# A change to a kernel

A Trainium2 kernel in Tile for eight cores. Each change is traced through the code before it is run; then its result is given, and at the end why.

## The inputs

The reference program's inputs, by name, type and shape, before any split over the cores:

~~~text
x: bfloat16 [2, 128, 256, 256]
L0_conv_W_qkv: bfloat16 [384, 128]
L0_conv_W_out: bfloat16 [128, 128]
L0_conv_rel_height: bfloat16 [23, 32]
L0_conv_rel_width: bfloat16 [23, 32]
L1_conv_w1: bfloat16 [128, 128, 5, 1]
L1_conv_w3: bfloat16 [128, 1, 3, 1]
L1_conv_w4: bfloat16 [128, 3, 1, 8]
~~~

## The kernel

This version passes the check below.

~~~python
import numpy as np
from concourse import mybir, bass
from concourse.libnrt import ArmIdentity, get_dma_mask_from_physical
from concourse.kernels.custom_comms.mesh import tile_mesh_allgather_device
AF = mybir.ActivationFunctionType
OP = mybir.AluOpType
BF = mybir.dt.bfloat16
F32 = mybir.dt.float32
GRP = [list(range(8))]
LOG = {ArmIdentity(k, n=128).logical: ArmIdentity(k, n=128) for k in range(128)}
SCALE = 32 ** -0.5
NEG = -1e30
LIM = 2.0 ** 40
EPS = 1e-5
CORD = [(4, 2), (6, 4), (10, 4), (14, 4), (18, 4), (22, 4), (26, 4), (30, 4), (34, 4), (38, 4), (42, 4), (46, 4), (50, 4), (54, 4), (0, 4), (58, 4), (62, 2)]
NCH = len(CORD)
CW = 1024
def sub8(m):
    bits = [i for i in range(16) if m >> i & 1]
    if len(bits) > 8:
        bits = bits[::2]
    return sum(1 << i for i in bits[:8])
def input_shard_spec():
    return {}
def constants():
    fl = np.zeros((8, 128, 12), np.float32)
    for c in range(8):
        s = c % 4
        fl[c, :, 0] = s > 0
        fl[c, :, 1] = s < 3
        fl[c, :, 2] = s == 0
        fl[c, :, 3] = s == 3
        fl[c, :, 4:] = [(1 / 16 if k // 4 == c // 4 else 0.0) for k in range(8)]
    e = np.zeros((128, 4, 64), np.float32)
    bias = np.zeros((128, 2), np.float32)
    for h in range(4):
        for a in range(6):
            for b in range(10):
                e[32 * h + a, h, a * 10 + b] = 1
                e[32 * h + 6 + b, h, a * 10 + b] = 1
        e[32 * h + 16, h, 60:] = 1
        bias[32 * h + 16] = NEG
        bias[32 * h + 12:32 * h + 16, 0] = NEG
        bias[32 * h + 6:32 * h + 10, 1] = NEG
    blk = np.kron(np.eye(32), np.ones((4, 4))).astype(np.float32)
    return fl, e, bias, blk, np.eye(128, dtype=np.float32)
def kernel(tc, ins, outs):
    nc = tc.nc
    pid = nc.partition_id()
    x, out = ins["x"], outs[0]
    fl_d, e_d, bias_d, blk_d, id_d = [nc.inline_tensor(a, name=n) for a, n in zip(constants(), ("c_fl", "c_e", "c_bias", "c_blk", "c_id"))]
    drecv = nc.dram_tensor("drecv", [7, 8, 128, CW], BF)
    with tc.sbuf_pool(name="pers", bufs=1) as pers:
        xn = pers.tile([128, 68, 256], BF, name="xn")
        ident = pers.tile([128, 128], BF, name="ident")
        blk = pers.tile([128, 128], F32, name="blk")
        flags = pers.tile([128, 12], F32, name="flags")
        eps = pers.tile([128, 1], F32, name="eps")
        WcT = pers.tile([128, 7, 128], BF, name="WcT")
        CcT = pers.tile([128, 4, 128], BF, name="CcT")
        W4 = pers.tile([128, 3, 128], BF, name="W4")
        halo = pers.tile([128, 2, 768], BF, name="halo")
        st2 = pers.tile([128, 33, 6], F32, name="st2")
        nc.scalar.preload_act_table_set("natural_log_exp_and_others")
        nc.vector.memset(eps[:], EPS)
        nc.gpsimd.dma_start(out=flags[:], in_=fl_d[bass.ds(pid, 1), :, :].rearrange("a p f -> (a p) f"))
        nc.gpsimd.dma_start(out=blk[:], in_=blk_d[:, :])
        nc.gpsimd.dma_start(out=ident[:], in_=id_d[:, :])
        def group_stats(pool, psum, sb, tag):
            every = pool.tile([128, 8, 2], F32, name=f"every{tag}")
            tile_mesh_allgather_device(tc, every[:], sb[:], "R p f -> S p R f", replica_groups=GRP)
            w = pool.tile([128, 2, 8], F32, name=f"w{tag}")
            nc.vector.tensor_tensor(out=w[:], in0=every[:].rearrange("p r f -> p f r"),
                                    in1=flags[:, 4:12].unsqueeze(1).to_broadcast([128, 2, 8]), op=OP.mult)
            m2 = pool.tile([128, 2], F32, name=f"m2{tag}")
            nc.vector.tensor_reduce(out=m2[:], in_=w[:], axis=mybir.AxisListType.X, op=OP.add)
            nc.tensor.matmul(psum, lhsT=blk[:], rhs=m2[:], start=True, stop=True)
            mr = pool.tile([128, 2], F32, name=f"mr{tag}")
            ms = pool.tile([128, 2], F32, name=f"ms{tag}")
            nc.vector.tensor_copy(mr[:], psum)
            nc.vector.tensor_tensor(out=ms[:, 0:1], in0=mr[:, 0:1], in1=mr[:, 0:1], op=OP.mult)
            nc.vector.tensor_tensor(out=ms[:, 1:2], in0=mr[:, 1:2], in1=ms[:, 0:1], op=OP.subtract)
            nc.vector.tensor_scalar(out=ms[:, 1:2], in0=ms[:, 1:2], scalar1=0.0, scalar2=None, op0=OP.max)
            nc.scalar.activation(out=ms[:, 0:1], in_=ms[:, 1:2], func=AF.Ln, bias=eps[:], scale=1.0)
            nc.scalar.activation(out=mr[:, 1:2], in_=ms[:, 0:1], func=AF.Exp, scale=-0.5)
            return mr
        with tc.sbuf_pool(name="p1", bufs=1) as p1, tc.sbuf_pool(name="p1b", bufs=2) as p1b:
            b, s = pid // 4, pid % 4
            def rows(at, n):
                return x[bass.ds(b, 1), :, bass.ds(at, n), :].rearrange("b c h w -> c (b h) w")
            for i in range(8):
                nc.sync.dma_start(out=xn[:, 2 + 8 * i:10 + 8 * i], in_=rows(s * 64 + 8 * i, 8))
            nc.sync.dma_start(out=xn[:, 0:2], in_=rows((s * 64 + 254) % 256, 2))
            nc.sync.dma_start(out=xn[:, 66:68], in_=rows((s * 64 + 64) % 256, 2))
            Wqk = p1.tile([32, 4, 128], BF, name="Wqk")
            RT = p1.tile([32, 18], BF, name="RT")
            Wn = p1.tile([128, 4, 128], BF, name="Wn")
            w3n = p1.tile([128, 3], BF, name="w3n")
            w4n = p1.tile([128, 3, 8], BF, name="w4n")
            Eh = p1.tile([128, 4, 64], BF, name="Eh")
            bias = p1.tile([128, 2], F32, name="bias")
            wq = ins["L0_conv_W_qkv"]
            nc.scalar.dma_start(out=Wqk[:], in_=wq[0:128, :].rearrange("(h d) c -> d h c", h=4))
            nc.scalar.dma_start(out=Wn[:, 0:3], in_=wq[:, :].rearrange("(k o) c -> o k c", k=3))
            nc.scalar.dma_start(out=Wn[:, 3], in_=ins["L0_conv_W_out"][:, :])
            with nc.allow_non_contiguous_dma(reason="tiny table"):
                nc.scalar.dma_start(out=RT[:, 0:9], in_=ins["L0_conv_rel_height"][5:22:2, :].rearrange("r d -> d r"))
                nc.scalar.dma_start(out=RT[:, 9:18], in_=ins["L0_conv_rel_width"][5:22:2, :].rearrange("r d -> d r"))
            nc.gpsimd.dma_start(out=Eh[:], in_=e_d[:, :, :])
            nc.gpsimd.dma_start(out=bias[:], in_=bias_d[:, :])
            Tt = p1.tile([128, 4, 18], BF, name="Tt")
            LF = p1.tile([128, 2, 4, 4, 4, 32], BF, name="LF")
            WT = p1.tile([128, 4, 128], BF, name="WT")
            WoT = WT[:, 3]
            WvT = WT[:, 2]
            ones = p1.tile([128, 32], BF, name="ones")
            lnb = p1.tile([128, 1], F32, name="lnb")
            acc = p1.tile([128, 96], F32, name="acc")
            ok = p1.tile([128, 96], F32, name="ok")
            okm = p1.tile([128, 1], F32, name="okm")
            one1 = p1.tile([128, 1], F32, name="one1")
            bad = p1.tile([1, 1], mybir.dt.int32, name="bad")
            ones64 = p1.tile([128, 64], BF, name="ones64")
            nc.gpsimd.memset(one1[:], 1.0)
            nc.gpsimd.memset(ones64[:], 1.0)
            nc.gpsimd.memset(halo[:], 0.0)
            w1n = p1.tile([128, 128, 5], BF, name="w1n")
            w3f = p1.tile([128, 3], F32, name="w3f")
            w3g = p1.tile([128, 3], F32, name="w3g")
            w1k = p1.tile([128, 5, 128], BF, name="w1k")
            tap = p1.tile([128, 5, 128], BF, name="tap")
            Wcn = p1.tile([128, 7, 128], F32, name="Wcn")
            Wcb = p1.tile([128, 4, 128], BF, name="Wcb")
            Ccn = p1.tile([128, 4, 128], BF, name="Ccn")
            zt = [p1.tile([128, 12, 260], BF, name=f"zt{i}") for i in range(2)]
            zus = [p1.tile([128, 4, 16, 64], BF, name=f"zu{i}") for i in range(2)]
            kzs = [p1.tile([128, 4, 16, 64], BF, name=f"kz{i}") for i in range(2)]
            qbs = [p1.tile([128, 4, 2, 512], BF, name=f"qb{i}") for i in range(2)]
            zsave = p1.tile([128, 2, 256], BF, name="zsave")
            knat = p1.tile([128, 68, 260], BF, name="knat")
            nc.vector.memset(lnb[:], 2.0 ** -62)
            nc.vector.memset(ones[:], 1.0)
            nc.vector.memset(LF[:], 0.0)
            nc.gpsimd.memset(qbs[0][:], 0.0)
            nc.gpsimd.memset(qbs[1][:], 0.0)
            for z in zt + [knat]:
                nc.gpsimd.memset(z[:, :, 0:2], 0.0)
                nc.gpsimd.memset(z[:, :, 258:260], 0.0)
            for z in zus + kzs:
                nc.gpsimd.memset(z[:, :, :, 60:64], 0.0)
            with tc.psum_pool(name="pw", bufs=2) as pw, tc.sbuf_pool(name="prep", bufs=1) as prep:
                nc.scalar.dma_start(out=w1n[:], in_=ins["L1_conv_w1"].rearrange("o i k u -> o i (k u)"))
                nc.scalar.dma_start(out=w3n[:], in_=ins["L1_conv_w3"].rearrange("o i s u -> o (i s u)"))
                nc.scalar.dma_start(out=w4n[:], in_=ins["L1_conv_w4"].rearrange("c k u g -> c k (u g)"))
                share = [3, 3, 3, 2, 3, 3, 3, 2]
                NB = sum(share)
                st1 = prep.tile([128, NB, 6], F32, name="st1")
                sa = prep.tile([128, 8, 2], F32, name="sa")
                junk = prep.tile([128, 4, 256], BF, name="junk")
                k = 0
                for i, m in enumerate(share):
                    r0 = 2 + 8 * i
                    for u in range(m):
                        nc.vector.bn_stats(out=st1[:, k], in_=xn[:, r0 + 2 * u:r0 + 2 * u + 2].rearrange("p a b -> p (a b)"))
                        k += 1
                    nc.scalar.activation(out=junk[:, 0:8 - 2 * m], in_=xn[:, r0 + 2 * m:r0 + 8], func=AF.Copy, accum_out=sa[:, i, 0:1])
                    nc.scalar.activation(out=junk[:, 0:8 - 2 * m], in_=xn[:, r0 + 2 * m:r0 + 8], func=AF.Square, accum_out=sa[:, i, 1:2])
                ag = prep.tile([128, 2], F32, name="ag")
                sb = prep.tile([128, 2], F32, name="sb")
                s2 = prep.tile([128, 2], F32, name="s2")
                nc.vector.bn_aggr(out=ag[:], in_=st1[:])
                nc.vector.tensor_tensor(out=sb[:, 0:1], in0=ag[:, 0:1], in1=ag[:, 0:1], op=OP.mult)
                nc.vector.tensor_tensor(out=ag[:, 1:2], in0=ag[:, 1:2], in1=sb[:, 0:1], op=OP.add)
                nc.vector.tensor_reduce(out=s2[:], in_=sa[:].rearrange("p j f -> p f j"), axis=mybir.AxisListType.X, op=OP.add)
                nc.vector.tensor_scalar(out=s2[:], in0=s2[:], scalar1=1 / 16384, scalar2=None, op0=OP.mult)
                nc.vector.scalar_tensor_tensor(out=sb[:], in0=ag[:], scalar=NB / 32, in1=s2[:], op0=OP.mult, op1=OP.add)
                pst = pw.tile([128, 2], F32, name="pst")
                mr = group_stats(p1, pst[:], sb, "a")
                pt = pw.tile([128, 4, 128], F32, name="pt")
                for j in range(4):
                    nc.tensor.matmul(pt[:, j], lhsT=Wn[:, j], rhs=ident[:], start=True, stop=True, skip_group_check=True)
                nc.vector.tensor_scalar(out=WT[:, 0], in0=pt[:, 0], scalar1=SCALE, scalar2=None, op0=OP.mult)
                nc.vector.tensor_copy(WT[:, 1:4], pt[:, 1:4])
                pr = pw.tile([128, 4, 18], F32, name="pr")
                for h in range(4):
                    nc.tensor.matmul(pr[:, h], lhsT=Wqk[:, h], rhs=RT[:], start=True, stop=True, skip_group_check=True)
                nc.vector.tensor_scalar(out=Tt[:], in0=pr[:], scalar1=SCALE, scalar2=None, op0=OP.mult)
                for w in range(2):
                    for a in range(4):
                        nc.vector.tensor_copy(LF[:, w, a, :, :, 0:6], Tt[:, :, 3 - a:9 - a].unsqueeze(1).to_broadcast([128, 4, 4, 6]))
                        nc.vector.tensor_copy(LF[:, w, :, a, :, 6 + 4 * w:12 + 4 * w],
                                              Tt[:, :, 12 - a:18 - a].unsqueeze(1).to_broadcast([128, 4, 4, 6]))
            with tc.psum_pool(name="pj", bufs=3) as pj, tc.psum_pool(name="psS", bufs=3) as psS, tc.psum_pool(name="psO", bufs=1) as psO, \
                    tc.sbuf_pool(name="p3", bufs=3) as p3:
                order = [0, 7, 1, 2, 3, 4, 5, 6]
                krow0 = {0: 0, 7: 0, 1: 4, 2: 4, 3: 4, 4: 4, 5: 4, 6: 4}
                krow1 = {6: 8}
                Fs = {}
                Qs = {}
                def patch(t, base, st):
                    py, px = divmod(st, 2)
                    a = t[:, base + py, px:px + 1]
                    return bass.AP(a.tensor, a.offset, [a.ap[0], [16, 16], [520, 6], [2, 10]])
                def prep_steps(n):
                    wi = order[n]
                    z, zu, kz = zt[n % 2], zus[n % 2], kzs[n % 2]
                    def mkz():
                        lo, hi = (0 if n < 2 else 2), (10 if wi == 6 else 12)
                        if n >= 2:
                            nc.vector.tensor_copy(z[:, 0:2, 2:258], zt[n % 2 if n == 2 else 1 - n % 2][:, 8:10, 2:258])
                        if wi == 6:
                            nc.vector.tensor_copy(z[:, 10:12, 2:258], zsave[:])
                        nc.vector.tensor_scalar(out=z[:, lo:hi, 2:258], in0=xn[:, 8 * wi + lo:8 * wi + hi], scalar1=mr[:, 0:1], scalar2=mr[:, 1:2],
                                                op0=OP.subtract, op1=OP.mult)
                        if wi == 7:
                            nc.vector.tensor_copy(zsave[:], z[:, 2:4, 2:258])
                        if wi == 0:
                            nc.vector.tensor_scalar(out=z[:, 0:2, 2:258], in0=z[:, 0:2, 2:258], scalar1=flags[:, 0:1], scalar2=None, op0=OP.mult)
                        if wi == 7:
                            nc.vector.tensor_scalar(out=z[:, 10:12, 2:258], in0=z[:, 10:12, 2:258], scalar1=flags[:, 1:2], scalar2=None, op0=OP.mult)
                    def mkk(i):
                        pk = pj.tile([128, 512], F32, name="pp")
                        nc.tensor.matmul(pk[:], lhsT=WT[:, 1], rhs=z[:, i:i + 2, 2:258], start=True, stop=True)
                        dst, srcp = knat[:, 8 * wi + i:8 * wi + i + 2, 2:258], pk[:].rearrange("p (a b) -> p a b", a=2)
                        if i % 4:
                            nc.scalar.copy(dst, srcp)
                        else:
                            nc.vector.tensor_copy(dst, srcp)
                    def mkq(st):
                        py, px = divmod(st, 2)
                        if st % 2 == 0:
                            Qs[n, st // 2] = p1b.tile([128, 2, 512], BF, name="qs")
                        qs = Qs[n, st // 2]
                        a = z[:, 2 + py, 2 + px:3 + px]
                        src = bass.AP(a.tensor, a.offset, [a.ap[0], [16, 16], [520, 4], [2, 8]])
                        pq = pj.tile([128, 512], F32, name="pp")
                        nc.tensor.matmul(pq[:], lhsT=WT[:, 0], rhs=src, start=True, stop=True)
                        nc.scalar.copy(qs[:, st % 2], pq[:])
                        if st % 2:
                            for h in range(4):
                                nc.sync.dma_start(out=qbs[st // 2][32 * h:32 * h + 32, h], in_=qs[32 * h:32 * h + 32])
                    def mkf(w, xh):
                        if w == 0 and xh == 0:
                            Fs[n] = p1b.tile([128, 4, 16, 4, 2, 4], BF, name="F")
                        Ff = Fs[n][:].rearrange("p s a x w y -> p (s a) x w y")
                        pf = pj.tile([128, 2, 4, 64], F32, name="pp")
                        for xx in range(2):
                            for yy in range(4):
                                xq = 2 * xh + xx
                                a = z[:, 2 + 2 * xq, 2 + 8 * w + 2 * yy:3 + 8 * w + 2 * yy]
                                src = bass.AP(a.tensor, a.offset, [a.ap[0], [260, 2], [1, 2], [16, 16]])
                                nc.tensor.matmul(pf[:, xx, yy], lhsT=LF[:, w, xq, yy].rearrange("p h f -> p (h f)"),
                                                 rhs=src, start=True, stop=True, skip_group_check=True)
                        nc.scalar.activation(out=Ff[:, :, 2 * xh:2 * xh + 2, w, :].rearrange("p a x y -> p x y a"), in_=pf[:], func=AF.Identity, bias=bias[:, w:w + 1])
                    def mkzu(st):
                        nc.gpsimd.tensor_copy(zu[:, st, :, 0:60].rearrange("p a (r c) -> p a r c", r=6), patch(z, 0, st))
                    def mkkz(st):
                        nc.gpsimd.tensor_copy(kz[:, st, :, 0:60].rearrange("p a (r c) -> p a r c", r=6), patch(knat, 8 * wi, st))
                    ks = [lambda i=i: mkk(i) for i in range(krow0[wi], krow1.get(wi, 12), 2)]
                    early = ks[:2]
                    ks = ks[2:]
                    slots = [ks + [lambda: mkzu(0), lambda: mkzu(1), lambda: mkzu(2), lambda: mkzu(3), lambda: mkkz(0)],
                             [lambda: mkq(0), lambda: mkq(1), lambda: mkf(0, 0), lambda: mkkz(1), lambda: mkkz(2), lambda: mkkz(3)],
                             [lambda: mkf(0, 1), lambda: mkf(1, 0), lambda: mkf(1, 1)],
                             []]
                    late = [lambda: mkq(2), lambda: mkq(3)]
                    return mkz, slots, late, early
                def scores(m, true_max=False):
                    n, st = divmod(m, 4)
                    kz, Qb, F = kzs[n % 2], qbs[st // 2], Fs[n]
                    P = p1b.tile([128, 8, 4, 32], BF, name="P")
                    for g in range(2):
                        S = psS.tile([128, 4, 4, 32], F32, name="S")
                        for h in range(4):
                            for half in range(2):
                                pr0 = 8 * half + 4 * g
                                nc.tensor.matmul(S[64 * half:64 * half + 64, :, h], lhsT=Eh[:, h],
                                                 rhs=F[:, st, pr0:pr0 + 4].rearrange("p a x w y -> p a (x w y)"),
                                                 start=(h == 0), stop=False, skip_group_check=True)
                        for j in range(4):
                            for half in range(2):
                                pr0 = 8 * half + 4 * g + j
                                nc.tensor.matmul(S[64 * half:64 * half + 64, j], lhsT=kz[:, st, pr0],
                                                 rhs=Qb[:, :, st % 2, 32 * pr0:32 * pr0 + 32], start=False,
                                                 stop=(j == 3 and not true_max), skip_group_check=True)
                        if true_max:
                            for half in range(2):
                                R = pj.tile([128, 4, 64], F32, name="pp")
                                for j in range(4):
                                    pr0 = 8 * half + 4 * g + j
                                    nc.tensor.matmul(R[:, j], lhsT=qpair(Qb, st, pr0), rhs=kz[:, st, pr0], start=(j == 0), stop=False, skip_group_check=True)
                                    for h in range(4):
                                        nc.tensor.matmul(R[32 * h:32 * h + 32, j], lhsT=F[:, st, pr0].rearrange("p x w y -> p (x w y)"),
                                                         rhs=Eh[:, h], start=False, stop=(j == 3), skip_group_check=True)
                                mx = p1b.tile([128, 4], F32, name="mx")
                                nc.vector.tensor_reduce(out=mx[:], in_=R[:], axis=mybir.AxisListType.X, op=OP.max)
                                for j in range(4):
                                    dg = p1b.tile([128, 128], BF, name="dg")
                                    nc.vector.tensor_scalar(out=dg[:], in0=ident[:], scalar1=mx[:, j:j + 1], scalar2=-1.0, op0=OP.mult, op1=OP.mult)
                                    nc.tensor.matmul(S[64 * half:64 * half + 64, j].rearrange("p h q -> p (h q)"), lhsT=ones64[:], rhs=dg[:],
                                                     start=False, stop=(j == 3), skip_group_check=True)
                        nc.scalar.activation(out=P[:, 4 * g:4 * g + 4], in_=S[:], func=AF.Exp, accum_out=acc[:, 3 * m + g:3 * m + g + 1])
                    return P
                def qpair(Qb, st, pr0):
                    t = p1b.tile([128, 4, 32], BF, name="qpair")
                    nc.vector.tensor_copy(t[:], Qb[:, :, st % 2, 32 * pr0:32 * pr0 + 32])
                    return t[:].rearrange("p h q -> p (h q)")
                def values(m, g, V):
                    n, st = divmod(m, 4)
                    zu = zus[n % 2]
                    pV = pj.tile([128, 4, 128], F32, name="pp")
                    for j in range(4):
                        for half in range(2):
                            nc.tensor.matmul(pV[64 * half:64 * half + 64, j], lhsT=zu[:, st, 8 * half + 4 * g + j], rhs=WvT,
                                             start=True, stop=True, skip_group_check=True)
                    nc.vector.tensor_copy(V[:, 4 * g:4 * g + 4], pV[:])
                def pv(P, V):
                    OL = psO.tile([128, 2, 512], F32, name="OL")
                    for half in range(2):
                        hp = slice(64 * half, 64 * half + 64)
                        for h in range(4):
                            nc.tensor.matmul(OL[32 * h:32 * h + 32, half, 256:512], lhsT=ones[hp, :], rhs=P[hp, :, h, :],
                                             start=True, stop=False, skip_group_check=True)
                    for j in range(8):
                        for half in range(2):
                            hp = slice(64 * half, 64 * half + 64)
                            for h in range(4):
                                nc.tensor.matmul(OL[32 * h:32 * h + 32, half, 32 * j:32 * j + 32], lhsT=V[hp, j, 32 * h:32 * h + 32],
                                                 rhs=P[hp, j, h, :], start=False, stop=(j == 7), skip_group_check=True)
                    rl = p1b.tile([128, 2, 256], F32, name="rl")
                    nc.scalar.activation(out=rl[:], in_=OL[:, :, 256:512], func=AF.Ln, bias=lnb[:])
                    return OL, rl
                def norm(m, OL, rl):
                    rb = p1b.tile([128, 2, 256], BF, name="rb")
                    nc.scalar.activation(out=rb[:], in_=rl[:], func=AF.Exp, scale=-1.0, accum_out=acc[:, 3 * m + 2:3 * m + 3])
                    On = p1b.tile([128, 16, 4, 8], BF, name="On")
                    nc.vector.tensor_tensor(out=On[:].rearrange("p (h a) x c -> p h (a x c)", h=2), in0=OL[:, :, 0:256], in1=rb[:], op=OP.mult)
                    return On
                def finish(m, On):
                    n, st = divmod(m, 4)
                    wi = order[n]
                    py, px = divmod(st, 2)
                    py_ = pj.tile([128, 4, 16, 8], F32, name="pp")
                    nc.tensor.matmul(py_[:], lhsT=WoT, rhs=On[:].rearrange("p a x c -> p x a c"), start=True, stop=True)
                    a = xn[:, 8 * wi + 2 + py, px:px + 1]
                    xin = bass.AP(a.tensor, a.offset, [a.ap[0], [512, 4], [8, 32], [2, 4]])
                    nc.vector.tensor_tensor(out=xin, in0=py_[:].rearrange("p x a (w y) -> p x (a w) y", w=2), in1=xin, op=OP.add)
                    nc.vector.bn_stats(out=st2[:, m], in_=bass.AP(a.tensor, a.offset, [a.ap[0], [512, 4], [2, 128]]))
                def conv_weights():
                    def a():
                        nc.gpsimd.tensor_copy(w3f[:], w3n[:])
                        nc.gpsimd.tensor_scalar(out=w3g[:], in0=w3f[:], scalar1=-1.0, scalar2=None, op0=OP.mult)
                        nc.gpsimd.tensor_copy(w1k[:], w1n[:].rearrange("p i k -> p k i"))
                        nc.gpsimd.memset(Wcn[:], 0.0)
                    def b(sft):
                        nc.gpsimd.tensor_scalar(out=tap[:], in0=w1k[:], scalar1=w3f[:, sft:sft + 1], scalar2=None, op0=OP.mult)
                        nc.gpsimd.tensor_tensor(out=Wcn[:, sft:sft + 5], in0=tap[:], in1=Wcn[:, sft:sft + 5], op=OP.add)
                    def c():
                        for j, (sft, k) in enumerate([(0, 3), (0, 4), (2, 0), (2, 1)]):
                            nc.gpsimd.tensor_scalar(out=Ccn[:, j], in0=w1k[:, k], scalar1=w3g[:, sft:sft + 1], scalar2=None, op0=OP.mult)
                        nc.gpsimd.tensor_copy(W4[:].rearrange("p k (a g) -> p k a g", g=8),
                                              w4n[:].unsqueeze(2).to_broadcast([128, 3, 16, 8]))
                    def cast(t0, m):
                        nc.gpsimd.tensor_copy(Wcb[:, 0:m], Wcn[:, t0:t0 + m])
                    def d(src, dst, t0, m):
                        pt = pj.tile([128, 4, 128], F32, name="pp")
                        for t in range(m):
                            nc.tensor.matmul(pt[:, t], lhsT=src[:, t], rhs=ident[:], start=True, stop=True, skip_group_check=True)
                        nc.vector.tensor_copy(dst[:, t0:t0 + m], pt[:, 0:m])
                    return [[a], [lambda: b(0)], [lambda: b(1)], [lambda: b(2)], [c, lambda: cast(0, 4)], [lambda: d(Wcb, WcT, 0, 4), lambda: cast(4, 3)],
                            [lambda: d(Wcb, WcT, 4, 3)], [lambda: d(Ccn, CcT, 0, 4)]]
                cw = conv_weights()
                preps = {n: prep_steps(n) for n in range(8)}
                z0, sl0, late0, early0 = preps[0]
                z0()
                for f in early0 + sl0[0][:-5] + [sl0[0][-1], sl0[0][-5]] + sl0[1][0:2] + [sl0[1][2], sl0[2][0], sl0[2][1], sl0[2][2]]:
                    f()
                for f in [sl0[1][3], sl0[0][-4], sl0[1][4], sl0[0][-3], sl0[1][5], sl0[0][-2]]:
                    f()
                preps[1][0]()
                for f in preps[1][3]:
                    f()
                Ps, Vs, Ons = {}, {}, {}
                with tc.manual_schedule():
                    for m in range(34):
                        n, st = divmod(m, 4)
                        work = []
                        if m < 32:
                            if n < 7:
                                work = list(preps[n + 1][1][st])
                            if st == 0:
                                work = preps[n][2] + work
                            if st == 1 and n < 6:
                                work = work + [preps[n + 2][0]]
                            if st == 3 and n < 6:
                                work = work + preps[n + 2][3]
                            if st >= 2 and n >= 1 and cw:
                                work = work + cw.pop(0)
                            Vs[m] = p1b.tile([128, 8, 128], BF, name="V")
                            values(m, 0, Vs[m])
                            Ps[m] = scores(m)
                        if m >= 2:
                            finish(m - 2, Ons.pop(m - 2))
                        for f in work[:1]:
                            f()
                        if m < 32:
                            values(m, 1, Vs[m])
                        if 1 <= m <= 32:
                            olr = pv(Ps.pop(m - 1), Vs.pop(m - 1))
                        for f in work[1:2]:
                            f()
                        if 1 <= m <= 32:
                            Ons[m - 1] = norm(m - 1, *olr)
                        for f in work[2:]:
                            f()
                nc.vector.tensor_scalar(out=ok[:], in0=acc[:], scalar1=LIM, scalar2=None, op0=OP.is_le)
                nc.vector.tensor_reduce(out=okm[:], in_=ok[:], axis=mybir.AxisListType.X, op=OP.min)
                pok = pj.tile([128, 512], F32, name="pp")
                nc.tensor.matmul(pok[0:1, 0:1], lhsT=okm[:], rhs=one1[:], start=True, stop=True)
                nc.vector.tensor_scalar(out=bad[:], in0=pok[0:1, 0:1], scalar1=127.5, scalar2=None, op0=OP.is_le)
                rv = nc.values_load(bad[0:1, 0:1], min_val=0, max_val=1, skip_runtime_bounds_check_because="is_le gives 0 or 1")
                with tc.If(rv != 0, preferred_fallthrough_block=False):
                    for i in range(8):
                        nc.sync.dma_start(out=xn[:, 2 + 8 * i:10 + 8 * i], in_=rows(s * 64 + 8 * i, 8))
                    for n in range(8):
                        mkz, slots, late, early = prep_steps(n)
                        mkz()
                        for f in early + slots[0] + slots[1] + slots[2] + late:
                            f()
                        for st in range(4):
                            m = 4 * n + st
                            V = p1b.tile([128, 8, 128], BF, name="V")
                            values(m, 0, V)
                            values(m, 1, V)
                            P = scores(m, true_max=True)
                            finish(m, norm(m, *pv(P, V)))
        with tc.sbuf_pool(name="p2", bufs=1) as p2, tc.sbuf_pool(name="p2b", bufs=3) as p2b, tc.psum_pool(name="pc", bufs=3) as pc:
            z2 = [p2.tile([128, 3, 260], BF, name="z2t")] + [p2.tile([128, 8, 260], BF, name=f"z2_{w}") for w in range(8)] + \
                [p2.tile([128, 3, 260], BF, name="z2b")]
            ag = p2.tile([128, 2], F32, name="ag2")
            sb = p2.tile([128, 2], F32, name="sb2")
            nc.vector.bn_aggr(out=ag[:], in_=st2[:, 0:32])
            nc.vector.tensor_copy(sb[:, 0:1], ag[:, 0:1])
            nc.vector.tensor_tensor(out=sb[:, 1:2], in0=ag[:, 0:1], in1=ag[:, 0:1], op=OP.mult)
            nc.vector.tensor_tensor(out=sb[:, 1:2], in0=ag[:, 1:2], in1=sb[:, 1:2], op=OP.add)
            for z in z2:
                nc.gpsimd.memset(z[:, :, 0:2], 0.0)
                nc.gpsimd.memset(z[:, :, 258:260], 0.0)
            with tc.manual_schedule(engines={mybir.EngineType.Pool, mybir.EngineType.PE}):
                wz = p2.tile([128, 512], BF, name="wz")
                nc.vector.memset(wz[:], 0.0)
                def warm(n):
                    pw = pc.tile([128, 512], F32, name="pb")
                    for i in range(n):
                        nc.tensor.matmul(pw[:], lhsT=WcT[:, 0], rhs=wz[:], start=True, stop=True)
                warm(16)
                pst = pc.tile([128, 2], F32, name="pa")
                mr = group_stats(p2, pst[:], sb, "b")
                warm(6)
                with tc.collective(replica_groups=GRP, shared_outs=[halo[:]], sems=1, stream="halo") as cc:
                    for arm in tc.SwitchCoreId([mybir.EngineType.Pool], n=128):
                        r = arm.logical % 8
                        base = arm.logical - r
                        for q, there, src in ((r + 1, 0, xn[:, 63:66]), (r - 1, 1, xn[:, 2:5])):
                            if q // 4 == r // 4 and 0 <= q < 8:
                                pa = LOG[base + q].pa
                                cc.remote_dma(halo[:, there], src.rearrange("p a b -> p (a b)"), remote_sem=cc.sems[0], pid=pa.pnc, routing_id=pa.rid,
                                              dma_engine_mask=sub8(get_dma_mask_from_physical(arm.pa.phys, pa.phys)))
                        cc.wait_inc(cc.sems[0], 8 if r % 4 in (0, 3) else 16, acquire=[halo[:]], block_collective=True)
            ng = p2.tile([128, 1], F32, name="ng")
            rf = p2.tile([128, 2], F32, name="rf")
            nc.vector.tensor_scalar(out=rf[:], in0=flags[:, 0:2], scalar1=mr[:, 1:2], scalar2=None, op0=OP.mult)
            nc.vector.tensor_scalar(out=ng[:], in0=mr[:, 0:1], scalar1=mr[:, 1:2], scalar2=-1.0, op0=OP.mult, op1=OP.mult)
            def zhalo(i, k):
                nc.vector.tensor_scalar(out=z2[i][:, :, 2:258], in0=halo[:, k].rearrange("p (r c) -> p r c", r=3),
                                        scalar1=mr[:, 0:1], scalar2=rf[:, k:k + 1], op0=OP.subtract, op1=OP.mult)
            def zmain(w, act=False):
                if act:
                    nc.scalar.activation(out=z2[w + 1][:, :, 2:258], in_=xn[:, 2 + 8 * w:10 + 8 * w], func=AF.Identity, bias=ng[:], scale=mr[:, 1:2])
                else:
                    nc.vector.tensor_scalar(out=z2[w + 1][:, :, 2:258], in0=xn[:, 2 + 8 * w:10 + 8 * w], scalar1=mr[:, 0:1], scalar2=mr[:, 1:2],
                                            op0=OP.subtract, op1=OP.mult)
            def zrow(r, c0):
                if r < 0:
                    return z2[0][:, r + 3, c0:c0 + 256]
                if r >= 64:
                    return z2[9][:, r - 64, c0:c0 + 256]
                return z2[1 + r // 8][:, r % 8, c0:c0 + 256]
            zc = p2.tile([128, 4, 256], BF, name="zc")
            def zedge(js):
                for j in js:
                    r, f = [(0, 2), (1, 2), (62, 3), (63, 3)][j]
                    nc.vector.tensor_scalar(out=zc[:, j], in0=zrow(r, 2), scalar1=flags[:, f:f + 1], scalar2=None, op0=OP.mult)
            zmain(0)
            zmain(1, True)
            for w in range(2, 8):
                zmain(w)
            zedge([0, 1, 2, 3])
            zhalo(0, 0)
            zhalo(9, 1)
            def zmm(ps, r, c0, lhsT, start, stop):
                if r % 8 == 7 or r == -1:
                    for i in range(2):
                        nc.tensor.matmul(ps[:, i], lhsT=lhsT, rhs=zrow(r + i, c0), start=start and i == 0, stop=stop and i == 1, skip_group_check=True)
                else:
                    t = z2[0][:, r + 3:r + 5] if r < 0 else z2[9][:, r - 64:r - 62] if r >= 64 else z2[1 + r // 8][:, r % 8:r % 8 + 2]
                    nc.tensor.matmul(ps[:], lhsT=lhsT, rhs=t[:, :, c0:c0 + 256], start=start, stop=stop, skip_group_check=True)
            def och(c):
                r0, n = CORD[c]
                return xn[:, 2 + r0:2 + r0 + n].rearrange("p a b -> p (a b)")
            for r0, nr in CORD:
                for r in range(r0, r0 + nr, 2):
                    pa = pc.tile([128, 2, 256], F32, name="pa")
                    pb = pc.tile([128, 2, 256], F32, name="pb")
                    for k in range(3):
                        zmm(pb, r, 2 * k, W4[:, k], k == 0, k == 2)
                    t4 = p2b.tile([128, 512], BF, name="t4")
                    nc.scalar.copy(t4[:], pb[:].rearrange("p a b -> p (a b)"))
                    edge = r in (0, 62)
                    for t in range(7):
                        zmm(pa, r + t - 3, 2, WcT[:, t], t == 0, t == 6 and not edge)
                    if edge:
                        i0 = 0 if r == 0 else 2
                        for i in range(2):
                            nc.tensor.matmul(pa[:, 0 if r == 0 else 1], lhsT=CcT[:, i0 + i], rhs=zc[:, i0 + i], start=False, stop=i == 1, skip_group_check=True)
                    pr = p2b.tile([128, 512], BF, name="pr")
                    nc.vector.tensor_tensor(out=pr[:], in0=pa[:].rearrange("p a b -> p (a b)"), in1=t4[:], op=OP.mult)
                    xr = xn[:, 2 + r:4 + r].rearrange("p a b -> p (a b)")
                    nc.vector.tensor_tensor(out=xr, in0=pr[:], in1=xr, op=OP.add)
            recv = p2.tile([128, 7, 8, CW], BF, name="recv")
            ov = out.rearrange("b c h w -> b c (h w)")
            def slot(k, c):
                w = CORD[c][1] * 256
                if c == NCH - 1:
                    return recv[:, k, 0, w:2 * w]
                return drecv[k, c // 2, :, 0:w] if c % 2 else recv[:, k, c // 2, 0:w]
            def landed(c):
                w = CORD[c][1] * 256
                if c == NCH - 1:
                    return recv[:, :, 0, w:2 * w]
                return drecv[:, c // 2] if c % 2 else recv[:, :, c // 2, 0:w]
            with tc.collective(replica_groups=GRP, shared_outs=[recv[:], drecv[:]], sems=NCH, stream="gather") as cc:
                for arm in tc.SwitchCoreId([mybir.EngineType.Pool, mybir.EngineType.SP], n=128):
                    r = arm.logical % 8
                    pa0 = LOG[arm.logical - r].pa
                    if r == 0:
                        cc.wait_entry_barrier(synchronizes=[recv[:], drecv[:]])
                        for c, (r0, nr) in enumerate(CORD):
                            nc.sync.dma_start(out=ov[0, :, bass.ds(r0 * 256, nr * 256)], in_=och(c))
                            cc.wait_inc(cc.sems[c], 56, acquire=[landed(c)], block_collective=True)
                            for k in range(1, 8):
                                bb, ss = divmod(k, 4)
                                nc.sync.dma_start(out=ov[bb, :, bass.ds(ss * 16384 + r0 * 256, nr * 256)], in_=slot(k - 1, c))
                    else:
                        mask = sub8(get_dma_mask_from_physical(arm.pa.phys, pa0.phys))
                        for c in range(NCH):
                            cc.remote_dma(slot(r - 1, c), och(c), remote_sem=cc.sems[c],
                                          pid=pa0.pnc, routing_id=pa0.rid, dma_engine_mask=mask)
~~~

## The check

Each version is built for the chip and then run in the instruction-level simulator with its race detector on. The run must end, and the outputs must be finite and agree with the reference within bounds. A version can fail by a data race, a semaphore race, a deadlock, NaN or inf, wrong values, a read of memory that it has not written, or a refusal by the build. The simulator fills memory that was never written with NaN and refuses most reads of bytes that still belong to an earlier tile. Tile gives a tile its slot at its first write; tiles of one tag take their slots in the order in which the code first writes them, while other ready work may be reordered; a deadlock over slots is found when the kernel is built. The race detector takes semaphore waits and drains, with what follows from them, as order. Queue order serves between TensorE's matmuls and transposes, except in the row-tile case below; on another engine it does not order a compute instruction's write after an earlier compute instruction's read, whatever the distance. It also counts as data races, when nothing orders them, two engines on one PSUM bank and 32-partition quadrant, reads included; two matmuls from different row tiles of one tiling mode into one bank and quadrant; and two Pool instructions in which different Q7 cores both read or both write the same 16 partitions, the cores being counted from each operand's start partition. A wait on an engine's compute instruction covers its earlier compute instructions. Most reads of SBUF or PSUM bytes last written under another tensor's name are refused, padding included.

## Change 1, to the kernel above

~~~diff
--- before.py
+++ after.py
@@ -61,6 +61,9 @@
         W4 = pers.tile([128, 3, 128], BF, name="W4")
         halo = pers.tile([128, 2, 768], BF, name="halo")
         st2 = pers.tile([128, 33, 6], F32, name="st2")
+        ag2 = pers.tile([128, 2], F32, name="ag2")
+        sb2 = pers.tile([128, 2], F32, name="sb2")
+        wz = pers.tile([128, 512], BF, name="wz")
         nc.scalar.preload_act_table_set("natural_log_exp_and_others")
         nc.vector.memset(eps[:], EPS)
         nc.gpsimd.dma_start(out=flags[:], in_=fl_d[bass.ds(pid, 1), :, :].rearrange("a p f -> (a p) f"))
@@ -122,6 +125,7 @@
             bad = p1.tile([1, 1], mybir.dt.int32, name="bad")
             ones64 = p1.tile([128, 64], BF, name="ones64")
             nc.gpsimd.memset(one1[:], 1.0)
+            nc.gpsimd.memset(wz[:], 0.0)
             nc.gpsimd.memset(ones64[:], 1.0)
             nc.gpsimd.memset(halo[:], 0.0)
             w1n = p1.tile([128, 128, 5], BF, name="w1n")
@@ -346,6 +350,11 @@
                     xin = bass.AP(a.tensor, a.offset, [a.ap[0], [512, 4], [8, 32], [2, 4]])
                     nc.vector.tensor_tensor(out=xin, in0=py_[:].rearrange("p x a (w y) -> p x (a w) y", w=2), in1=xin, op=OP.add)
                     nc.vector.bn_stats(out=st2[:, m], in_=bass.AP(a.tensor, a.offset, [a.ap[0], [512, 4], [2, 128]]))
+                def own_stats():
+                    nc.vector.bn_aggr(out=ag2[:], in_=st2[:, 0:32])
+                    nc.vector.tensor_copy(sb2[:, 0:1], ag2[:, 0:1])
+                    nc.vector.tensor_tensor(out=sb2[:, 1:2], in0=ag2[:, 0:1], in1=ag2[:, 0:1], op=OP.mult)
+                    nc.vector.tensor_tensor(out=sb2[:, 1:2], in0=ag2[:, 1:2], in1=sb2[:, 1:2], op=OP.add)
                 def conv_weights():
                     def a():
                         nc.gpsimd.tensor_copy(w3f[:], w3n[:])
@@ -419,6 +428,7 @@
                 nc.tensor.matmul(pok[0:1, 0:1], lhsT=okm[:], rhs=one1[:], start=True, stop=True)
                 nc.vector.tensor_scalar(out=bad[:], in0=pok[0:1, 0:1], scalar1=127.5, scalar2=None, op0=OP.is_le)
                 rv = nc.values_load(bad[0:1, 0:1], min_val=0, max_val=1, skip_runtime_bounds_check_because="is_le gives 0 or 1")
+                own_stats()
                 with tc.If(rv != 0, preferred_fallthrough_block=False):
                     for i in range(8):
                         nc.sync.dma_start(out=xn[:, 2 + 8 * i:10 + 8 * i], in_=rows(s * 64 + 8 * i, 8))
@@ -434,29 +444,22 @@
                             values(m, 1, V)
                             P = scores(m, true_max=True)
                             finish(m, norm(m, *pv(P, V)))
+                    own_stats()
         with tc.sbuf_pool(name="p2", bufs=1) as p2, tc.sbuf_pool(name="p2b", bufs=3) as p2b, tc.psum_pool(name="pc", bufs=3) as pc:
             z2 = [p2.tile([128, 3, 260], BF, name="z2t")] + [p2.tile([128, 8, 260], BF, name=f"z2_{w}") for w in range(8)] + \
                 [p2.tile([128, 3, 260], BF, name="z2b")]
-            ag = p2.tile([128, 2], F32, name="ag2")
-            sb = p2.tile([128, 2], F32, name="sb2")
-            nc.vector.bn_aggr(out=ag[:], in_=st2[:, 0:32])
-            nc.vector.tensor_copy(sb[:, 0:1], ag[:, 0:1])
-            nc.vector.tensor_tensor(out=sb[:, 1:2], in0=ag[:, 0:1], in1=ag[:, 0:1], op=OP.mult)
-            nc.vector.tensor_tensor(out=sb[:, 1:2], in0=ag[:, 1:2], in1=sb[:, 1:2], op=OP.add)
             for z in z2:
                 nc.gpsimd.memset(z[:, :, 0:2], 0.0)
                 nc.gpsimd.memset(z[:, :, 258:260], 0.0)
             with tc.manual_schedule(engines={mybir.EngineType.Pool, mybir.EngineType.PE}):
-                wz = p2.tile([128, 512], BF, name="wz")
-                nc.vector.memset(wz[:], 0.0)
                 def warm(n):
                     pw = pc.tile([128, 512], F32, name="pb")
                     for i in range(n):
                         nc.tensor.matmul(pw[:], lhsT=WcT[:, 0], rhs=wz[:], start=True, stop=True)
-                warm(16)
+                warm(4)
                 pst = pc.tile([128, 2], F32, name="pa")
-                mr = group_stats(p2, pst[:], sb, "b")
-                warm(6)
+                mr = group_stats(p2, pst[:], sb2, "b")
+                warm(12)
                 with tc.collective(replica_groups=GRP, shared_outs=[halo[:]], sems=1, stream="halo") as cc:
                     for arm in tc.SwitchCoreId([mybir.EngineType.Pool], n=128):
                         r = arm.logical % 8
@@ -492,12 +495,11 @@
                     r, f = [(0, 2), (1, 2), (62, 3), (63, 3)][j]
                     nc.vector.tensor_scalar(out=zc[:, j], in0=zrow(r, 2), scalar1=flags[:, f:f + 1], scalar2=None, op0=OP.mult)
             zmain(0)
-            zmain(1, True)
-            for w in range(2, 8):
-                zmain(w)
-            zedge([0, 1, 2, 3])
-            zhalo(0, 0)
-            zhalo(9, 1)
+            zmain(1)
+            zmain(2, True)
+            todo = {1: [lambda: zmain(3, True)], 2: [lambda: zmain(4)], 4: [lambda: zmain(5, True)], 6: [lambda: zmain(6)],
+                    8: [lambda: zmain(7, True)], 10: [lambda: zedge([0, 1])], 11: [lambda: zhalo(0, 0)], 12: [lambda: zedge([2, 3])],
+                    13: [lambda: zhalo(9, 1)]}
             def zmm(ps, r, c0, lhsT, start, stop):
                 if r % 8 == 7 or r == -1:
                     for i in range(2):
@@ -508,7 +510,9 @@
             def och(c):
                 r0, n = CORD[c]
                 return xn[:, 2 + r0:2 + r0 + n].rearrange("p a b -> p (a b)")
-            for r0, nr in CORD:
+            for c, (r0, nr) in enumerate(CORD):
+                for f in todo.pop(c, []):
+                    f()
                 for r in range(r0, r0 + nr, 2):
                     pa = pc.tile([128, 2, 256], F32, name="pa")
                     pb = pc.tile([128, 2, 256], F32, name="pb")
~~~

### Trace

1. Hunks in order.
- `pers` gains `ag2`, `sb2` (fp32 [128,2]) and `wz` (bf16 [128,512]).
- `nc.gpsimd.memset(wz[:], 0.0)` joins the early Pool memsets.
- `own_stats()` is defined: four Vector ops from `st2` to `ag2` and `sb2`.
- It is called after `values_load`, before `tc.If`.
- It is called again at the end of the `If` body.
- The `p2` versions of `ag`, `sb`, `wz` and their writers go; `warm(16)`/`warm(6)` become `warm(4)`/`warm(12)`; `group_stats` takes `sb2`.
- `zmain(3..7)`, both `zedge` and both `zhalo` move into `todo`, keyed by chunk index; `zmain(2)`, `(3)`, `(5)`, `(7)` go to ScalarE and `zmain(1)` to VectorE.
- The convolution loop gets `enumerate` and runs `todo.pop(c, [])` before each chunk.

2. Space. `pers` grows by 32 + 32 + 1024 = 1088 bytes and is live during the first phase.
- Old `pers`: 34816 (xn) + 256 + 512 + 64 + 32 + 1792 + 1024 + 768 + 3072 + 800 = 43136; new 44224.
- `p1` is about 120992, with `knat` 35360, the `zu`/`kz`/`qb` pairs 3 × 16384, `zt` 12480 and `LF` 8192.
- `p1b` is 2 × 14880 = 29760; `prep` is about 2752.
- The sum is 197728, against about 208 KiB = 212992 usable, by the Trainium skill's SBUF page.
- Second phase: 44224 + `z2` 36416 + `recv` 114688 + `zc` 2048 + `p2b` 6144 + small 288 = 203808, about 9 KB below the limit. Those bytes only moved from `p2` to `pers`. Both phases fit.

3. Who writes `wz`, `ag2`, `sb2` before the first read?
- `wz` is wholly written by the Pool memset, under its own name, in a pool that outlives `p1`. Its reader is `nc.tensor.matmul(pw[:], lhsT=WcT[:, 0], rhs=wz[:], ...)`. The dependency crosses engines and Tile places the wait. The tile is SBUF, so Pool may write it.
- `ag2[:, 0:2]` comes whole from `bn_aggr`. `sb2[:, 0:1]` comes from the copy, `sb2[:, 1:2]` from the multiply, then the add. Every read column is written, and the four are the removed operations with new names. Same-engine read-after-write needs a semaphore on VectorE, as the skill's VectorE page warns; Tile tracks these tiles and emits it.

4. Does `st2[:, 0:32]` hold everything at the first call? `finish(m - 2, ...)` runs for m = 2..33, so it writes st2 indices 0..31. The first call follows the whole loop. Index 32 is not read. Complete.

5. What if the fallback runs? The `If` body reloads `xn` and repeats `finish` for m = 0..31, rewriting every `st2` column that is read. `own_stats()` stands at the indentation of `for n in range(8)`, hence inside the `If` and after its loops. So `sb2` is recomputed from the new columns. When the branch is skipped, the first result stands and matches the untouched `xn`. Is either version stale? No: each path leaves `sb2` derived from the final `st2`. The body is scheduled as one unit, so the outer call cannot slip into it, and the write-after-read and write-after-write on `sb2` and `ag2` are ordinary tracked dependences.

6. Does `group_stats(p2, pst[:], sb2, "b")` lose an order that the removed block gave? The removed block gave Vector-to-collective order through `sb`; now the same comes through `sb2`. The receive tile `everyb` is a `p2` tile over released bytes, whose readiness belongs to the slot release and the collective, not to `sb`. The helper's inside is not printed, so nothing more is claimed of it.

7. The warm-up. `pw` has tag `pb` and `pst` tag `pa`, each with three buffers: six banks in total. First writes on PE: `pw` in slot pb0, `pst` in pa0, second `pw` in pb1. The convolution's first `pb` takes pb2, and later ones take freed slots. `warm(12)` has no consumer, and TensorE matmuls into one bank from one row tile are ordered by the queue. Could `pst` be held up behind something that waits for it? Only four independent matmuls precede it. No cycle.

8. Do deferred `zmain` calls come before their readers? A pair at r reads z rows r−3 to r+4.
- c=0, r=4: rows 1..8; blocks 0 to 2 (rows 0..23) exist.
- c=3, r=16: up to row 20.
- c=4, r=20: up to 24, block 3, issued at c=1.
- c=6, r=28: up to 32, block 4, issued at c=2.
- c=8, r=36: up to 40, block 5, issued at c=4.
- c=10, r=44: up to 48, block 6, issued at c=6.
- c=12, r=52: up to 56, block 7, issued at c=8.
- c=13, r=56: up to 60.
All hold.

9. The edges. c=14 is rows 0..3: r=0 reads −3..4, so `z2[0]`, from `zhalo(0, 0)` at c=11; `zc[:, 0:2]` comes from c=10, reading rows 0 and 1 of block 0. c=15, r=60, t=6 calls `zmm` at 63, whose `r % 8 == 7` branch reads row 64: `z2[9]`, written at c=13. c=16, r=62 needs `zc[:, 2:4]`, written at c=12 from rows 62 and 63, block 7 (c=8). No earlier chunk touches `z2[0]`: c=0 starts at row 1. The keys 1, 2, 4, 6, 8, 10, 11, 12, 13 are all reached.

10. The sharper question: `xr` updates `xn` in place, so could a late `zmain` normalise already-updated rows? Block 3 (rows 24..31) is read at c=1, first updated at c=5 (r=24). Block 4 is read at c=2, updated from r=32 in c=7. Block 5: c=4 against r=40 in c=9. Block 6: c=6 against r=48 in c=11. Block 7: c=8 against r=56 in c=13. Each read precedes its write in code, and Tile turns the ScalarE-read, VectorE-write pairs into waits.

11. Halo sends read `xn[:, 63:66]` and `xn[:, 2:5]`, rows 61..63 and 0..2. Those rows are written only at c=14, 15 and 16. Chunks 0 to 10 may now run before the halo lands, but update `xn` rows 4..45 only. `zhalo` still stands in code after the collective's `acquire=[halo[:]]` and before c=14. The write-after-read against the sends is the tracked dependency on overlapping `xn` bytes; the zhalo order never signalled a send's end.

12. Operands: `zmain(w, True)` takes `bias=ng[:]` and `scale=mr[:, 1:2]`, fp32 [128,1], both written before. The lambdas carry constants, and `c` as a loop name is captured by no closure; `och(c)` has its own parameter. `mr` has been rebound before any lambda runs.

13. Weighing: nothing found fails. The riskiest new access is the late `zmain(7, True)` read of `xn` beside in-place updates, closed by `8: [lambda: zmain(7, True)]` against the first update of row 56 at c=13. What remains is unprinted collective behaviour. The forecast is a pass.

Verdict before the run: it passes the check (chance of passing: 88 in 100).

### Result

The version passed the check.

## Why change 1 passed

A near version deadlocked:

~~~text
concourse.bass_interp.DeadlockException: Deadlock detected!
Core 0, ins I-310, BassTilePoolBoundary (release boundary of pool prep) from kernel.py::155 deadlocked waiting for instruction I-16352, InstRemoteDMABroadcastHostgenTriggerAnt from custom_comms/mesh.py::144 to complete in instruction I-310
Core 0, ins I-16300, BassTilePoolBoundary (alloc boundary of pool p2) from kernel.py::448 deadlocked waiting for instruction I-310, BassTilePoolBoundary (release boundary of pool prep) from kernel.py::155 to complete in instruction I-16300
[cut]
~~~

From that version to this one:

~~~diff
--- before.py
+++ after.py
@@ -62,6 +62,6 @@
         halo = pers.tile([128, 2, 768], BF, name="halo")
         st2 = pers.tile([128, 33, 6], F32, name="st2")
-        ag = pers.tile([128, 2], F32, name="ag2")
-        sb = pers.tile([128, 2], F32, name="sb2")
+        ag2 = pers.tile([128, 2], F32, name="ag2")
+        sb2 = pers.tile([128, 2], F32, name="sb2")
         wz = pers.tile([128, 512], BF, name="wz")
         nc.scalar.preload_act_table_set("natural_log_exp_and_others")
@@ -352,8 +352,8 @@
                     nc.vector.bn_stats(out=st2[:, m], in_=bass.AP(a.tensor, a.offset, [a.ap[0], [512, 4], [2, 128]]))
                 def own_stats():
-                    nc.vector.bn_aggr(out=ag[:], in_=st2[:, 0:32])
-                    nc.vector.tensor_copy(sb[:, 0:1], ag[:, 0:1])
-                    nc.vector.tensor_tensor(out=sb[:, 1:2], in0=ag[:, 0:1], in1=ag[:, 0:1], op=OP.mult)
-                    nc.vector.tensor_tensor(out=sb[:, 1:2], in0=ag[:, 1:2], in1=sb[:, 1:2], op=OP.add)
+                    nc.vector.bn_aggr(out=ag2[:], in_=st2[:, 0:32])
+                    nc.vector.tensor_copy(sb2[:, 0:1], ag2[:, 0:1])
+                    nc.vector.tensor_tensor(out=sb2[:, 1:2], in0=ag2[:, 0:1], in1=ag2[:, 0:1], op=OP.mult)
+                    nc.vector.tensor_tensor(out=sb2[:, 1:2], in0=ag2[:, 1:2], in1=sb2[:, 1:2], op=OP.add)
                 def conv_weights():
                     def a():
@@ -459,5 +459,5 @@
                 warm(4)
                 pst = pc.tile([128, 2], F32, name="pa")
-                mr = group_stats(p2, pst[:], sb, "b")
+                mr = group_stats(p2, pst[:], sb2, "b")
                 warm(12)
                 with tc.collective(replica_groups=GRP, shared_outs=[halo[:]], sems=1, stream="halo") as cc:
~~~

The easy place to break was Python name binding. The function `kernel` already assigns `ag = prep.tile([128, 2], F32, name="ag")` and `sb = prep.tile([128, 2], F32, name="sb")` for the first statistics. The passing version calls the persistent tiles `ag2 = pers.tile(...)` and `sb2 = pers.tile(...)`, which nothing rebinds, so `own_stats()` and `group_stats(p2, pst[:], sb2, "b")` really use `pers`.

The near version called them `ag` and `sb`. The `prep` assignments ran later and replaced both names. By the time `own_stats()` ran and `group_stats(p2, pst[:], sb, "b")` was traced, they meant the `prep` tiles, so `prep` could not be released before the second gather had read `sb`.

The message shows this: I-310, the release of `prep`, waits for the remote DMA I-16352, and I-16300, the allocation of `p2`, waits for I-310. The part closing the cycle is cut; likely I-16352 must follow I-16300, since its destination `every` is a `p2` tile. The kernel before the change was protected by reassigning the names with `p2.tile` after `prep`. The rule comes from the code (a closure reads the current binding) and the message (a pool's release waits for its tiles' last accessor).

The trace in hindsight. The forecast was right. Recounted: 43136 and 44224 bytes for `pers`, 197728 and 203808 for the phases, the chunk rows of steps 8 and 9, and the first updates of step 10.

Steps 8 to 10 close the reordering of `zmain`, and steps 4 and 5 close `st2`. Step 3 checked that `ag2` and `sb2` are written before they are read, but did not ask whether an existing assignment rebinds those names; step 12 asked that only of `mr` and `c`. So the risk that the near version met was left untested.

Step 6 rested on the unprinted inside of the gather helper; the result settles that doubt for the simulator only. The chip was not run.

To carry over. When a change moves a tile to an outer pool and reads it from a closure or later code, search the whole enclosing function for other assignments to that name. A rebinding to an inner pool's tile extends that pool's life to the late reader, and can deadlock against a later pool's allocation.
